# Shared-expert weight split moved from GpSimd to VectorE, with the last-tile schedule on ScalarE, TensorE and the DMA queue reordered

A Trainium2 kernel in raw Bass, reviewed for correctness before it was run.

## The reference

~~~python
import numpy as np
import jax
import jax.numpy as jnp
def _softmax(x, axis=-1):
    return jax.nn.softmax(x, axis=axis)
def _gelu(x):
    return jax.nn.gelu(x, approximate=True)
def _silu(x):
    return jax.nn.silu(x)
def _sigmoid(x):
    return jax.nn.sigmoid(x)
def _layernorm(x, axis=-1, eps=1e-05):
    m = jnp.mean(x, axis=axis, keepdims=True)
    v = jnp.var(x, axis=axis, keepdims=True)
    return (x - m) / jnp.sqrt(v + eps)
def _scatter_add(tgt, idx, src, axis=0):
    return tgt.at[idx].add(src)
def _segment_sum(src, seg, n):
    return jax.ops.segment_sum(src, seg, n)
kernel_name = 'mk_seq_postln_d1_jaxref_r4_8657d5'
def setup_inputs(seed: int=0):
    np.random.seed(seed)
    _w = jnp.asarray
    def _L0_attn_setup():
        import jax, jax.numpy as jnp
        import numpy as np
        H = 16
        EPS_DEN = 1e-06
        def _decay_scan(x, decay, init):
            xT = jnp.moveaxis(x, 2, 0)
            def step(s, xt):
                s = decay * s + xt
                return (s, s)
            _, ys = jax.lax.scan(step, init, xT)
            return jnp.moveaxis(ys, 0, 2)
        def _phi(z):
            return jax.nn.elu(z) + 1.0
        def _reference_tuple_inner(x, w_qkv, w_out, decay_param):
            B, T, Hid = x.shape
            D = Hid // H
            qkv = x @ w_qkv
            q, k, v = jnp.split(qkv, 3, axis=-1)
            def to_bhtd(t):
                return t.reshape(B, T, H, D).transpose(0, 2, 1, 3)
            q = _phi(to_bhtd(q))
            k = _phi(to_bhtd(k))
            v = to_bhtd(v)
            decay = jax.nn.sigmoid(decay_param).reshape(1, H, 1)
            init = jnp.zeros((B, H, D), dtype=x.dtype)
            running_kv = _decay_scan(k * v, decay, init)
            running_ksum = _decay_scan(k, decay, init)
            den = jnp.clip(jnp.sum(q * running_ksum, axis=-1, keepdims=True), EPS_DEN, None)
            out = q * running_kv / den
            out = out.transpose(0, 2, 1, 3).reshape(B, T, Hid) @ w_out
            new_kv = running_kv[:, :, -1, :]
            new_ksum = running_ksum[:, :, -1, :]
            return (out, new_kv, new_ksum)
        key = jax.random.key(seed)
        k1, k2, k3 = jax.random.split(key, 3)
        x = jax.random.normal(k1, (2, 1024, 512), dtype=jnp.float32)
        w_qkv = jax.random.normal(k2, (512, 1536), dtype=jnp.float32) * 0.02
        w_out = jax.random.normal(k3, (512, 512), dtype=jnp.float32) * 0.02
        decay_param = jnp.full((H,), 0.95, dtype=jnp.float32)
        return {'x': x, 'w_qkv': w_qkv, 'w_out': w_out, 'decay_param': decay_param}
    _L0_attn_in = _L0_attn_setup()
    def _L0_ffn_setup():
        import jax, jax.numpy as jnp
        import numpy as np
        E = 64
        K = 6
        CAP = 128
        SCALE = 1.0
        H = 512
        I = 192
        SI = I * 2
        B, S = (2, 256)
        def _moe(x, gate_w, gate_up_proj, down_proj, shared_gate_w, shared_up_w, shared_down_w):
            b, s, h = x.shape
            T = b * s
            xf = x.reshape(T, h)
            scores = jax.nn.softmax(xf @ gate_w.T, axis=-1)
            topk_w, topk_idx = jax.lax.top_k(scores, K)
            topk_w = topk_w * SCALE
            flat_e = topk_idx.reshape(-1)
            order = jnp.argsort(flat_e)
            sorted_e = flat_e[order]
            sorted_tok = (order // K).astype(jnp.int32)
            sorted_w = topk_w.reshape(-1)[order]
            counts = jnp.zeros((E,), jnp.int32).at[flat_e].add(1)
            offsets = jnp.cumsum(counts) - counts
            pos = jnp.arange(T * K, dtype=jnp.int32) - offsets[sorted_e]
            buf_tok = jnp.full((E, CAP), T, jnp.int32).at[sorted_e, pos].set(sorted_tok, mode='drop')
            buf_w = jnp.zeros((E, CAP), x.dtype).at[sorted_e, pos].set(sorted_w, mode='drop')
            xp = jnp.concatenate([xf, jnp.zeros((1, h), x.dtype)], axis=0)
            gx = xp[buf_tok]
            gu = jnp.einsum('ech,ehi->eci', gx, gate_up_proj)
            g, u = jnp.split(gu, 2, axis=-1)
            hid = jax.nn.silu(g) * u
            eo = jnp.einsum('eci,eih->ech', hid, down_proj) * buf_w[..., None]
            routed = jnp.zeros((T + 1, h), x.dtype).at[buf_tok.reshape(-1)].add(eo.reshape(-1, h))[:T]
            shared = jax.nn.silu(xf @ shared_gate_w.T) * (xf @ shared_up_w.T) @ shared_down_w.T
            return (routed + shared).reshape(b, s, h)
        key = jax.random.key(seed)
        ks = jax.random.split(key, 7)
        x = jax.random.normal(ks[0], (B, S, H), jnp.float32)
        gate_w = jax.random.normal(ks[1], (E, H), jnp.float32) * 0.02
        gate_up_proj = jax.random.normal(ks[2], (E, H, 2 * I), jnp.float32) * 0.02
        down_proj = jax.random.normal(ks[3], (E, I, H), jnp.float32) * 0.02
        shared_gate_w = jax.random.normal(ks[4], (SI, H), jnp.float32) * 0.02
        shared_up_w = jax.random.normal(ks[5], (SI, H), jnp.float32) * 0.02
        shared_down_w = jax.random.normal(ks[6], (H, SI), jnp.float32) * 0.02
        return dict(x=x, gate_w=gate_w, gate_up_proj=gate_up_proj, down_proj=down_proj, shared_gate_w=shared_gate_w, shared_up_w=shared_up_w, shared_down_w=shared_down_w)
    _L0_ffn_in = _L0_ffn_setup()
    _d = {'L0_attn_x': _L0_attn_in['x'], 'L0_attn_w_qkv': _L0_attn_in['w_qkv'], 'L0_attn_w_out': _L0_attn_in['w_out'], 'L0_attn_decay_param': _L0_attn_in['decay_param'], 'L0_ffn_gate_w': _L0_ffn_in['gate_w'], 'L0_ffn_gate_up_proj': _L0_ffn_in['gate_up_proj'], 'L0_ffn_down_proj': _L0_ffn_in['down_proj'], 'L0_ffn_shared_gate_w': _L0_ffn_in['shared_gate_w'], 'L0_ffn_shared_up_w': _L0_ffn_in['shared_up_w'], 'L0_ffn_shared_down_w': _L0_ffn_in['shared_down_w']}
    _x0 = _d['L0_attn_x']
    _d['L0_attn_x'] = jax.random.normal(jax.random.fold_in(jax.random.key(seed), 1), (1, 4096, 512), dtype=_x0.dtype)
    del _x0
    return _d
def reference(L0_attn_x, L0_attn_w_qkv, L0_attn_w_out, L0_attn_decay_param, L0_ffn_gate_w, L0_ffn_gate_up_proj, L0_ffn_down_proj, L0_ffn_shared_gate_w, L0_ffn_shared_up_w, L0_ffn_shared_down_w):
    def _L0_attn_ref(x, w_qkv, w_out, decay_param):
        import jax, jax.numpy as jnp
        import numpy as np
        H = 16
        EPS_DEN = 1e-06
        def _decay_scan(x, decay, init):
            xT = jnp.moveaxis(x, 2, 0)
            def step(s, xt):
                s = decay * s + xt
                return (s, s)
            _, ys = jax.lax.scan(step, init, xT)
            return jnp.moveaxis(ys, 0, 2)
        def _phi(z):
            return jax.nn.elu(z) + 1.0
        def _reference_tuple_inner(x, w_qkv, w_out, decay_param):
            B, T, Hid = x.shape
            D = Hid // H
            qkv = x @ w_qkv
            q, k, v = jnp.split(qkv, 3, axis=-1)
            def to_bhtd(t):
                return t.reshape(B, T, H, D).transpose(0, 2, 1, 3)
            q = _phi(to_bhtd(q))
            k = _phi(to_bhtd(k))
            v = to_bhtd(v)
            decay = jax.nn.sigmoid(decay_param).reshape(1, H, 1)
            init = jnp.zeros((B, H, D), dtype=x.dtype)
            running_kv = _decay_scan(k * v, decay, init)
            running_ksum = _decay_scan(k, decay, init)
            den = jnp.clip(jnp.sum(q * running_ksum, axis=-1, keepdims=True), EPS_DEN, None)
            out = q * running_kv / den
            out = out.transpose(0, 2, 1, 3).reshape(B, T, Hid) @ w_out
            new_kv = running_kv[:, :, -1, :]
            new_ksum = running_ksum[:, :, -1, :]
            return (out, new_kv, new_ksum)
        return _reference_tuple_inner(x, w_qkv, w_out, decay_param)[0]
    def _L0_ffn_ref(x, gate_w, gate_up_proj, down_proj, shared_gate_w, shared_up_w, shared_down_w):
        import jax, jax.numpy as jnp
        import numpy as np
        E = 64
        K = 6
        CAP = 128
        SCALE = 1.0
        H = 512
        I = 192
        SI = I * 2
        B, S = (2, 256)
        def _moe(x, gate_w, gate_up_proj, down_proj, shared_gate_w, shared_up_w, shared_down_w):
            b, s, h = x.shape
            T = b * s
            xf = x.reshape(T, h)
            scores = jax.nn.softmax(xf @ gate_w.T, axis=-1)
            topk_w, topk_idx = jax.lax.top_k(scores, K)
            topk_w = topk_w * SCALE
            flat_e = topk_idx.reshape(-1)
            order = jnp.argsort(flat_e)
            sorted_e = flat_e[order]
            sorted_tok = (order // K).astype(jnp.int32)
            sorted_w = topk_w.reshape(-1)[order]
            counts = jnp.zeros((E,), jnp.int32).at[flat_e].add(1)
            offsets = jnp.cumsum(counts) - counts
            pos = jnp.arange(T * K, dtype=jnp.int32) - offsets[sorted_e]
            buf_tok = jnp.full((E, CAP), T, jnp.int32).at[sorted_e, pos].set(sorted_tok, mode='drop')
            buf_w = jnp.zeros((E, CAP), x.dtype).at[sorted_e, pos].set(sorted_w, mode='drop')
            xp = jnp.concatenate([xf, jnp.zeros((1, h), x.dtype)], axis=0)
            gx = xp[buf_tok]
            gu = jnp.einsum('ech,ehi->eci', gx, gate_up_proj)
            g, u = jnp.split(gu, 2, axis=-1)
            hid = jax.nn.silu(g) * u
            eo = jnp.einsum('eci,eih->ech', hid, down_proj) * buf_w[..., None]
            routed = jnp.zeros((T + 1, h), x.dtype).at[buf_tok.reshape(-1)].add(eo.reshape(-1, h))[:T]
            shared = jax.nn.silu(xf @ shared_gate_w.T) * (xf @ shared_up_w.T) @ shared_down_w.T
            return (routed + shared).reshape(b, s, h)
        return _moe(x, gate_w, gate_up_proj, down_proj, shared_gate_w, shared_up_w, shared_down_w)
    x = L0_attn_x
    x = _layernorm(x + _L0_attn_ref(x, L0_attn_w_qkv, L0_attn_w_out, L0_attn_decay_param), axis=-1)
    x = _layernorm(x + _L0_ffn_ref(x, L0_ffn_gate_w, L0_ffn_gate_up_proj, L0_ffn_down_proj, L0_ffn_shared_gate_w, L0_ffn_shared_up_w, L0_ffn_shared_down_w), axis=-1)
    return x
_drawn_inputs = setup_inputs
def setup_inputs(seed=0):
    import zlib
    import numpy as np
    out = dict(_drawn_inputs(seed))
    spreads = {'L0_attn_decay_param': (0.949999988079071, 0.6)}
    factors = {'L0_attn_w_qkv': 8.0,
     'L0_attn_w_out': 8.0,
     'L0_ffn_gate_w': 8.0,
     'L0_ffn_gate_up_proj': 8.0,
     'L0_ffn_down_proj': 8.0}
    for name, (base, spread) in spreads.items():
        noise = np.random.default_rng([zlib.crc32(name.encode()), seed]).standard_normal(out[name].shape)
        drawn = base * np.exp(spread * noise) if base else spread * noise
        out[name] = jnp.asarray(drawn.astype(out[name].dtype))
    for name, factor in factors.items():
        out[name] = (out[name] * factor).astype(out[name].dtype)
    return out
~~~

## The kernel before

This version passed the check below.

Parts that the change does not touch are left out, as marked.

~~~python
from contextlib import ExitStack
import numpy as np
import concourse.bass as bass
from concourse import mybir
F32 = mybir.dt.float32
F32R = mybir.dt.float32r
BF16 = mybir.dt.bfloat16
U32 = mybir.dt.uint32
ALU = mybir.AluOpType
ACT = mybir.ActivationFunctionType
AX = mybir.AxisListType
P = 128
HEADS = 16
TOP_K = 6
CAP = 128
HALF = 32
BIG = 1 << 19
LOWEST, HIGHEST = -3.0e38, 3.0e38
EPS_NORM = 1e-5
EPS_DEN = 1e-6
class Map:
    def __init__(self, nc, start, end):
# ... lines 23 to 31 left out
def build(nc, x, x_t, w_qkv, w_out, decay_param, gate_t, w_gu, w_down, sg_t, su_t, sd_t, out):
    T, D = x.shape
    E, _, _, GU = w_gu.shape
    I = GU // 2
    SI = sg_t.shape[1]
    BT = 512
    NB = T // BT
    NJ = BT // P
    NT = T // P
    KC = D // P
    SC = SI // P
    IH = I // 2
    SLOTS = E * CAP
    HW = D // HEADS
    TAIL = 3
    EARLY = NB - TAIL
    NG, ND, NXG, AHEAD = 4, 3, 5, 3
    STEPS = NB * KC
    UNITS = 2 * SC + NJ // 2
    assert SC < NJ and KC == NJ and SI == GU and NB % 2 == 0
    x1_dram = nc.dram_tensor("x1_rows", (T, D + E), F32, kind="Internal").ap()
    x1t_dram = nc.dram_tensor("x1_turned", (NB, P, KC, BT), F32, kind="Internal").ap()
    acc_dram = [nc.dram_tensor(f"acc_rows{i}", (T, D), F32, kind="Internal").ap() for i in range(2)]
    table_dram = nc.dram_tensor("slot_table", (SLOTS, 1), U32, kind="Internal").ap()
# ... lines 56 to 66 left out
    FRING = 8
# ... lines 68 to 128 left out
    over_lo = Map(nc, lo_at, xs_at)
    su_hi = over_lo.place("su_hi", [P, KC, SI], F32R)
    su_lo = over_lo.place("su_lo", [P, KC, SI], F32R)
    sg_lo = over_lo.place("sg_lo", [P, KC, SI], F32R)
    hid_lo = over_lo.place("hid_lo", [P, SC, BT], F32R)
    over_hi = Map(nc, hi_at, lo_at)
    x1t_lo = over_hi.place("x1t_lo", [P, KC, BT], F32R)
    sg_hi = over_hi.place("sg_hi", [P, KC, SI], F32R)
    hid_hi = over_hi.place("hid_hi", [P, SC, BT], F32R)
    silu_s = over_hi.place("silu_s", [P, BT])
# ... lines 139 to 141 left out
    x1t_hi = Map(nc, x_at + 2 * half, x_at + 3 * half).place("x1t_hi", [P, KC, BT], F32R)
    sd_hi = Map(nc, x_at + half, x_at + 2 * half).place("sd_hi", [P, SC, D], F32R)
    sd_lo = Map(nc, x_at + 3 * half, x_at + 4 * half).place("sd_lo", [P, SC, D], F32R)
    shared_stage = Map(nc, both.at - 2 * 4 * (KC * GU + 2 * D), both.at)
    sg_stage = shared_stage.place("sg_stage", [P, KC, SI])
    su_stage = shared_stage.place("su_stage", [P, KC, SI])
    sd_stage = shared_stage.place("sd_stage", [P, SC, D])
    late = Map(nc, projected_end, kept_from)
    wgu_at += [late.at + 4 * i * KC * GU for i in range(NG - 2)]
# ... lines 151 to 172 left out
    NFA, NFB = 5, 4
# ... lines 174 to 180 left out
    NE, NEO = E, len(eo)
    PARTS = (1, 2, 0)
# ... lines 183 to 185 left out
    NSTAGE = len(stage_items)
    qkv_staged = {(c, n): m + 1 for m, (kind, c, n) in enumerate(stage_items) if kind == "qkv"}
    x_staged = {c: m + 1 for m, (kind, c, n) in enumerate(stage_items) if kind == "x"}
    FIRST_SPLITS = 5
    STAGED_FROM = {}
# ... lines 191 to 196 left out
    OUT = {(2, 2): 0, (3, 0): 1, (3, 1): 2, (3, 2): 3}
    DIVIDE = {(1, 0): 0, (1, 1): 1, (1, 2): 2, (2, 0): 3}
# ... lines 199 to 209 left out
    LAST = NT - NJ
    AMONG_LAST = 8
    done = AMONG_LAST
    COVER = 6
    BEFORE_EXPERTS = (COVER - 3, 2, 1)
# ... lines 215 to 225 left out
    SKIP, UNITS_LEFT = 5, TAIL * UNITS
# ... lines 227 to 236 left out
    NFIN = len(fin_order)
# ... lines 238 to 243 left out
                if n == max(last_fin(m - NFB), last_fin(m - NFA) if m >= NFA else 0)]
    assert all(any(m in loads_behind(n) for n in range(fin_no[block_order[m], 0])) for m in range(NFB, NB))
    eo_slot = [e % NEO for e in range(NE)]
    rows_take = {}
    with ExitStack() as ctx:
        def sem(name):
            return ctx.enter_context(nc.semaphore(name))
        def sems(name, n):
            return [sem(f"{name}{i}") for i in range(n)]
        banks = [ctx.enter_context(nc.psum_tensor(f"bank{i}", [P, 512], F32)) for i in range(8)]
        proj_ps, turn_ps, rows_ps, small_ps, count_ps = banks[0:3], banks[3], banks[4], banks[5], banks[7]
        send_ps = [banks[6], banks[4]]
        xg_ps, gu_ps, ht_ps, eo_ps = banks[3], banks[4:6], banks[6], banks[7]
        decay_in, gate_in, table_cleared, table_in = sem("decay_in"), sem("gate_in"), sem("table_cleared"), sem("table_in")
        shared_in = {name: sem(f"shared_in_{name}") for name in "gud"}
        stage_in, x_in, xres_in = sems("stage_in", NJ), sems("x_in", 2), sems("xres_in", 2)
        x1_out, acc_out, x1t_out, score_out = sems("x1_out", NJ), sems("acc_out", NJ), sems("x1t_out", 2), sems("score_out", 2)
        scattered = sem("scattered")
        gu_in, dn_in, xg_in, rows_added = sems("gu_in", NG), sems("dn_in", ND), sems("xg_in", NXG), sems("rows_added", 2)
        zeroed, x1t_in = sem("zeroed"), sem("x1t_in")
        fin_in, odd_in, fin_out = sems("fin_in", NFA), sems("odd_in", NFB), sems("fin_out", NFA)
        consts, x_lo_done, num_done = sem("consts"), sem("x_lo_done"), sem("num_done")
        eps_added, rstd_done, shift_done, shared_split = sem("eps_added"), sem("rstd_done"), sem("shift_done"), sem("shared_split")
        fin_mean_done, fin_var_done, fin_rstd_done, fin_shift_done = (
            sem("fin_mean_done"), sem("fin_var_done"), sem("fin_rstd_done"), sem("fin_shift_done"))
        stage_hi, x_hi_done, exp_decay, phi_parts = sem("stage_hi"), sem("x_hi_done"), sem("exp_decay"), sem("phi_parts")
        state_done, rden_hi_done, att_hi_done, applied = sem("state_done"), sem("rden_hi_done"), sem("att_hi_done"), sem("applied")
        x1t_done, e_route_done, score_done = sem("x1t_done"), sem("e_route_done"), sem("score_done")
        logits_done, neg_max_done = sem("logits_done"), sem("neg_max_done")
        shared_hi_done, x1t_hi_done, tanh_done, hid_hi_done, rows_copied = (
            sem("shared_hi_done"), sem("x1t_hi_done"), sem("tanh_done"), sem("hid_hi_done"), sem("rows_copied"))
        fin_squared, fin_applied = sem("fin_squared"), sem("fin_applied")
        xgt_hi_done, wgu_hi_done, tanh_e_done, hid_et_done, eo_done = (
            sem("xgt_hi_done"), sem("wgu_hi_done"), sem("tanh_e_done"), sem("hid_et_done"), sem("eo_done"))
        stage_lo, x_lo_first, decay_done = sem("stage_lo"), sem("x_lo_first"), sem("decay_done")
        phi_k_done, run_k_done, kv_done, run_kv_done = sem("phi_k_done"), sem("run_k_done"), sem("kv_done"), sem("run_kv_done")
        phi_q_done, qk_done, den_clipped, rden_done, rden_lo_done = (
            sem("phi_q_done"), sem("qk_done"), sem("den_clipped"), sem("rden_done"), sem("rden_lo_done"))
        div_done, att_lo_done, x1_added, stats_done, mv_done = (
            sem("div_done"), sem("att_lo_done"), sem("x1_added"), sem("stats_done"), sem("mv_done"))
        top_done, six_kept, six_replaced, any_done, r_sum_done = (
            sem("top_done"), sem("six_kept"), sem("six_replaced"), sem("any_done"), sem("r_sum_done"))
        placed_done, nearest_done, slot_done = sem("placed_done"), sem("nearest_done"), sem("slot_done")
        sd_split = sem("sd_split")
        x1t_lo_done, silu_done, hid_s_done, hid_lo_done, fin_joined, fin_added = (
            sem("x1t_lo_done"), sem("silu_done"), sem("hid_s_done"), sem("hid_lo_done"), sem("fin_joined"), sem("fin_added"))
        xgt_lo_done, wgu_lo_done, silu_e_done, hid_e_done = sem("xgt_lo_done"), sem("wgu_lo_done"), sem("silu_e_done"), sem("hid_e_done")
        k_mm, v_mm, q_mm, heads_mm, rden_mm, send_mm, out_mm = (
            sem("k_mm"), sem("v_mm"), sem("q_mm"), sem("heads_mm"), sem("rden_mm"), sem("send_mm"), sem("out_mm"))
        turn_mm, score_mm, before_mm, rest_mm = sem("turn_mm"), sem("score_mm"), sem("before_mm"), sem("rest_mm")
        g_mm, u_mm, down_mm = sem("g_mm"), sem("u_mm"), sem("down_mm")
        xgt_mm, gu_mm, ht_mm, eo_mm = sem("xgt_mm"), sem("gu_mm"), sem("ht_mm"), sem("eo_mm")
        C_IDENT, C_BEFORE, C_SUM, C_SEND, C_HALF, C_TOKEN, C_TABLE, C_ZEROS, C_PADS = 2, 10, 13, 22, 23, 24, 25, 26, 27
        freed = []
        for s in range(STEPS):
            freed += [(phi_parts, 2 * s + 1), (kv_done, s + 1), (phi_parts, 2 * s + 2)]
        for b in range(NB):
            for c in range(SC):
                freed += [(silu_done, SC * b + c + 1), (hid_s_done, SC * b + c + 1)]
            for j in range(NJ):
                rows_take[b, j] = len(freed)
                freed.append((rows_copied, NJ * b + j + 1) if b < EARLY else (fin_added, fin_no[b, j] + 1))
        def unit_take(b):
            return 3 * STEPS + b * (2 * SC + NJ)
        def x1_slot(i):
            return (NSTAGE + i) % NJ
        block = ctx.enter_context(nc.Block())
        @block.sync
        def _(sp):
# ... lines 313 to 336 left out
            def load_xres(b, j):
# ... lines 338 to 340 left out
                sp.dma_start(xres[i % 2][:, :], x[i * P:(i + 1) * P, :]).then_inc(xres_in[i % 2], 16)
            def load_gate_up(e):
                if e >= NG:
                    sp.wait_ge(gu_mm, e - NG + 1)
# ... lines 345 to 399 left out
            sp.dma_start(gate_sb[:, :, :], gate_t.rearrange("(k p) n -> p k n", p=P)).then_inc(gate_in, 16)
            sp.wait_ge(consts, C_TABLE)
            sp.dma_start(table_v, table_sb[:, :]).then_inc(table_cleared, 16)
            for it in range(NB):
                for c in range(KC):
                    step(it, c)
                    if (it, c) == (1, 0):
                        sp.dma_start(sg_stage[:, :, :], sg_t.rearrange("(k p) n -> p k n", p=P)).then_inc(shared_in["g"], 16)
                        sp.dma_start(su_stage[:, :, :], su_t.rearrange("(k p) n -> p k n", p=P)).then_inc(shared_in["u"], 16)
                        sp.dma_start(sd_stage[:, :, :], sd_t.rearrange("(k p) n -> p k n", p=P)).then_inc(shared_in["d"], 16)
                        sp.wait_ge(consts, C_ZEROS)
                    if it >= 1 and c == 1:
                        clear_sums(it - 1)
                    if it == 1 and c == 3:
                        clear_sums(NB - 1)
                    if (it, c) == (NB - 1, 0):
                        sp.wait_ge(q_mm, KC * (NB - 1))
                        for lane in range(2):
                            sp.wait_ge(x1t_out[lane], 16 * NJ // 2)
                        sp.dma_start(x1t_stage[:, :, :], x1t_dram[0]).then_inc(x1t_in, 16)
            load_xres(NB - 1, 0)
            load_xres(NB - 1, 1)
            sp.wait_ge(shared_split, 2)
            for e in range(2):
                load_gate_up(e)
            sp.wait_ge(num_done, STEPS)
            sp.wait_ge(qk_done, STEPS)
            sp.wait_ge(state_done, STEPS)
            for e in range(2, NG):
                load_gate_up(e)
            for e in range(2, ND):
                load_down(e)
            store_turned(LAST - 3)
            store_x1(LAST - 3)
            store_x1(LAST - 2)
            store_x1(LAST - 1)
            store_score(LAST - 4)
            store_turned(LAST - 2)
            store_score(LAST - 3)
            store_turned(LAST - 1)
            store_score(LAST - 2)
            load_xres(NB - 1, 2)
            load_xres(NB - 1, 3)
            store_score(LAST - 1)
            sp.wait_ge(sd_split, 1)
            for e in range(2):
                load_down(e)
            for i in range(LAST, NT):
                store_x1(i)
                store_turned(i)
                store_score(i)
            for lane in range(2):
                sp.wait_ge(x1t_out[lane], 16 * NT // 2)
            for lane in range(NJ):
                sp.wait_ge(x1_out[lane], 16 * NT // NJ)
                sp.wait_ge(acc_out[lane], 16 * NT // NJ)
            sp.wait_ge(scattered, 16 * TOP_K * NT)
            sp.dma_start(table_sb[:, :], table_v).then_inc(table_in, 16)
            for e in range(NE):
                if e + NG < NE:
                    load_gate_up(e + NG)
                if e and e - 1 + ND < NE:
                    load_down(e - 1 + ND)
            def load_sums(m):
                b = block_order[m]
                rows = slice(b * BT, (b + 1) * BT)
                if m >= NFB:
# ... lines 467 to 487 left out
        def _(act):
# ... lines 489 to 523 left out
            def apply(n, buf):
                act.wait_ge(shift_done, n + 1)
                i = n % len(mv)
                act.activation(buf, buf, ACT.Identity, bias=shift[i][:, 0:1], scale=rstd[i][:, 0:1]).then_inc(applied, 1)
# ... lines 528 to 533 left out
            def scale_score(i):
# ... lines 535 to 538 left out
                act.activation(score[i % 2][:, :], e_route[:, :], ACT.Copy, scale=r_sum[:, 0:1]).then_inc(score_done, 1)
            def apply_x1(i):
                apply(i, x1_sb[x1_slot(i)][:, :])
            def copy_turned(i):
                act.wait_ge(turn_mm, i + 1)
                if i >= 2:
# ... lines 545 to 552 left out
            def copy_logits(i):
# ... lines 554 to 564 left out
                act.activation(e_route[:, :], logits[:, 0:E], ACT.Exp, bias=neg_max[:, 0:1],
                               accum_out=e_sum[:, :]).then_inc(e_route_done, 1)
            def split_shared(n, name, hi, view):
                act.wait_ge(shared_in[name], 16)
                act.wait_ge(q_mm, KC * (NB - 1) + n + 2)
                act.copy(hi[:, :, :], view[:, :, :]).then_inc(shared_hi_done, 1)
            def split_x1t(b):
                act.wait_ge(x1t_in, 16 * (b + 1))
# ... lines 573 to 616 left out
            def step(it, c):
# ... lines 618 to 635 left out
                for i in ready:
                    apply_x1(i)
                if tile is not None:
                    copy_turned(tile)
                mix(it, c, 1)
                feature_parts(s, 1)
                act.wait_ge(run_k_done, s + 1)
                act.copy(state[:, c, 0:1], run_k[:, BT - 1:BT])
                act.wait_ge(run_kv_done, s + 1)
                act.copy(state[:, c, 1:2], run_kv[:, BT - 1:BT]).then_inc(state_done, 1)
                if it == 0:
                    for m in STAGED_FROM[c, 2]:
                        stage_split(m)
                split_att()
                if c == 0 and it:
                    rden_high(it - 1)
                if tile is not None:
                    copy_logits(tile)
                mix(it, c, 2)
            for k in range(2):
                split_x(0, k)
            for m in range(FIRST_SPLITS):
                stage_split(m)
            act.wait_ge(decay_in, 16)
            act.activation(decay[:, :], decay[:, :], ACT.Exp, scale=-1.0).then_inc(exp_decay, 1)
            for it in range(NB):
                for c in range(KC):
                    step(it, c)
                    if (it, c) == (NB - 1, 1):
                        split_shared(0, "u", su_hi, su_stage)
                    if (it, c) == (NB - 1, 2):
                        split_shared(1, "g", sg_hi, sg_stage)
                        split_x1t(0)
            apply_x1(LAST - 3)
            apply_x1(LAST - 2)
            copy_turned(LAST - 3)
            scale_score(LAST - 4)
            apply_x1(LAST - 1)
            copy_logits(LAST - 3)
            rden_high(NB - 1)
            unit()
            copy_turned(LAST - 2)
            scale_score(LAST - 3)
            divided[0] += 2
            split_att()
            copy_logits(LAST - 2)
            divided[0] += 2
            split_att()
            copy_turned(LAST - 1)
            scale_score(LAST - 2)
            unit()
            unit()
            copy_logits(LAST - 1)
            scale_score(LAST - 1)
            split_shared(2, "d", sd_hi, sd_stage)
            apply_x1(LAST)
            unit()
            copy_turned(LAST)
            apply_x1(LAST + 1)
            copy_logits(LAST)
            scale_score(LAST)
            unit()
            copy_turned(LAST + 1)
            apply_x1(LAST + 2)
            copy_logits(LAST + 1)
            scale_score(LAST + 1)
            unit()
            copy_turned(LAST + 2)
            apply_x1(LAST + 3)
            copy_logits(LAST + 2)
            scale_score(LAST + 2)
            unit()
            copy_turned(LAST + 3)
            copy_logits(LAST + 3)
            scale_score(LAST + 3)
            unit()
            def split_rows(e):
                act.wait_ge(xgt_mm, e + 1)
                if e >= 2:
                    act.wait_ge(gu_mm, e - 1)
                act.copy(xgt_hi[e % 2][:, :, :], xg_ps[:, :].rearrange("p (k s) -> p k s", k=KC)).then_inc(xgt_hi_done, 1)
            def split_expert(e):
                act.wait_ge(gu_in[e % NG], 16 * (e // NG + 1))
                if e >= 2:
                    act.wait_ge(gu_mm, e - 1)
                act.copy(wgu_hi[e % 2][:, :, :], wgu_buf[e % NG][:, :, :]).then_inc(wgu_hi_done, 1)
            def scale_rows(e):
                act.wait_ge(eo_mm, e + 1)
                if e >= NEO:
                    act.wait_ge(rows_added[e % 2], 16 * ((e - NEO) // 2 + 1))
                act.activation(eo[eo_slot[e]][:, :], eo_ps[:, :], ACT.Copy, scale=xg[e % NXG][:, D + e:D + e + 1]).then_inc(eo_done, 1)
            for _ in range(BEFORE_EXPERTS[0]):
                unit()
            act.wait_ge(rest_mm, NT)
            act.wait_ge(out_mm, NT)
# ... lines 731 to 796 left out
        def _(dve):
            def stage_split(m):
# ... lines 799 to 801 left out
                if kind == "qkv":
                    hi = wqkv_hi[:, 3 * c + n, :, :]
                    dve.tensor_tensor(wqkv_lo[:, 3 * c + n, :, :], buf[:, :].rearrange("p (k n) -> p k n", k=KC),
                                      hi.bitcast(F32), ALU.subtract).then_inc(stage_lo, 1)
                elif kind == "x":
                    dve.tensor_tensor(x_lo[0][:, c, :], buf[:, :], x_hi[0][:, c, :].bitcast(F32), ALU.subtract).then_inc(stage_lo, 1)
                else:
                    dve.tensor_tensor(wout_lo[:, c, :], buf[:, :], wout_hi[:, c, :].bitcast(F32), ALU.subtract).then_inc(stage_lo, 1)
            att_at, divided = [0], [0]
            def split_att():
                while att_at[0] < divided[0]:
# ... lines 813 to 817 left out
                    dve.tensor_tensor(att_lo[:, n % KC, :], num[n % len(num)][:, :], att_hi[:, n % KC, :].bitcast(F32),
                                      ALU.subtract).then_inc(att_lo_done, 1)
            def norm(n, buf):
                i = n % len(mv)
# ... lines 822 to 863 left out
            def rden_low(b):
# ... lines 865 to 867 left out
                low = rden_parts[HALF:HALF + HEADS, :]
                dve.tensor_tensor(low, send_ps[0][HALF:HALF + HEADS, :], low.bitcast(F32), ALU.subtract).then_inc(rden_lo_done, 1)
            def top(i):
                dve.wait_ge(logits_done, i + 1)
# ... lines 872 to 910 left out
            def split_x1t(b):
                if b == 0:
                    dve.wait_ge(q_mm, KC * (NB - 1) + 2)
                for k in range(KC):
                    dve.wait_ge(x1t_hi_done, KC * b + k + 1)
                    dve.tensor_tensor(x1t_lo[:, k, :], x1t_stage[:, k, :], x1t_hi[:, k, :].bitcast(F32),
                                      ALU.subtract).then_inc(x1t_lo_done, 1)
            def finish_tile(n):
                b, j = fin_order[n]
# ... lines 920 to 936 left out
            def unit():
                b, part = divmod(unit_at[0], UNITS)
                unit_at[0] += 1
                if part < 2 * SC:
# ... lines 941 to 949 left out
                    else:
# ... lines 951 to 958 left out
                        if b:
                            dve.wait_ge(down_mm, NJ * b)
                        dve.tensor_tensor(hid_lo[:, c, :], hid_s[:, :], hid_hi[:, c, :].bitcast(F32), ALU.subtract).then_inc(hid_lo_done, 1)
                elif part == 2 * SC and b + 1 < NB:
                    split_x1t(b + 1)
# ... lines 964 to 1020 left out
                if c == 0 and it:
                    rden_low(it - 1)
                if before_tile is not None:
                    place(before_tile)
                if tile is not None:
                    top(tile)
                mix(it, c, 2)
            for k in range(2):
                dve.wait_ge(x_hi_done, k + 1)
                dve.tensor_tensor(x_lo[0][:, k, :], x_stage[k][:, :], x_hi[0][:, k, :].bitcast(F32), ALU.subtract).then_inc(x_lo_first, 1)
            for m in range(FIRST_SPLITS):
                stage_split(m)
            dve.wait_ge(exp_decay, 1)
            dve.tensor_scalar(decay[:, :], decay[:, :], 1.0, None, ALU.add).then_inc(decay_done, 1)
            dve.wait_ge(decay_done, 1)
            dve.reciprocal(decay[:, :], decay[:, :]).then_inc(decay_done, 1)
            dve.memset(state[:, :, :], 0.0).then_inc(decay_done, 2)
            for it in range(NB):
                for c in range(KC):
                    step(it, c)
                    if (it, c) == (NB - 1, 2):
                        split_x1t(0)
            route(LAST - 4)
            sums(NB - 1, 0)
            place(LAST - 4)
            sums(NB - 1, 1)
            top(LAST - 3)
            route(LAST - 3)
            rden_low(NB - 1)
            unit()
            place(LAST - 3)
            divide(NB - 1, 0)
            divide(NB - 1, 1)
            top(LAST - 2)
            split_att()
            route(LAST - 2)
            divide(NB - 1, 2)
            divide(NB - 1, 3)
            place(LAST - 2)
            split_att()
            unit()
            unit()
            top(LAST - 1)
            route(LAST - 1)
            add_x1(LAST)
            place(LAST - 1)
            add_x1(LAST + 1)
            add_x1(LAST + 2)
            add_x1(LAST + 3)
            dve.wait_ge(shared_hi_done, 3)
            dve.tensor_tensor(sd_lo[:, :, :], sd_stage[:, :, :], sd_hi[:, :, :].bitcast(F32), ALU.subtract).then_inc(sd_split, 1)
            unit()
            top(LAST)
            route(LAST)
            place(LAST)
            unit()
            top(LAST + 1)
            route(LAST + 1)
            place(LAST + 1)
            unit()
            top(LAST + 2)
            route(LAST + 2)
            place(LAST + 2)
            unit()
            top(LAST + 3)
            route(LAST + 3)
            place(LAST + 3)
            unit()
            def split_rows(e):
                dve.wait_ge(xgt_hi_done, e + 1)
                if e >= 2:
                    dve.wait_ge(gu_mm, e - 1)
                dve.tensor_tensor(xgt_lo[e % 2][:, :, :], xg_ps[:, :].rearrange("p (k s) -> p k s", k=KC),
                                  xgt_hi[e % 2][:, :, :].bitcast(F32), ALU.subtract).then_inc(xgt_lo_done, 1)
            def split_expert(e):
                dve.wait_ge(wgu_hi_done, e + 1)
                dve.tensor_tensor(wgu_lo[e % NG][:, :, :], wgu_buf[e % NG][:, :, :], wgu_hi[e % 2][:, :, :].bitcast(F32),
                                  ALU.subtract).then_inc(wgu_lo_done, 1)
            for _ in range(BEFORE_EXPERTS[0]):
                unit()
# ... lines 1101 to 1145 left out
        def _(pool):
# ... lines 1147 to 1192 left out
            def norm(n):
                i = n % len(mv)
                pool.wait_ge(mv_done, n + 1)
                if n >= len(mv):
                    pool.wait_ge(applied, n - len(mv) + 1)
                pool.tensor_scalar(rstd[i][:, :], mv[i][:, 1:2], EPS_NORM, None, ALU.add).then_inc(eps_added, 1)
                pool.wait_ge(eps_added, n + 1)
                pool.tensor_tensor(rstd[i][:, :], rstd[i][:, :], minus_half[:, :], ALU.pow).then_inc(rstd_done, 1)
                pool.wait_ge(rstd_done, n + 1)
                pool.tensor_scalar(shift[i][:, :], mv[i][:, 0:1], rstd[i][:, 0:1], -1.0, ALU.mult, ALU.mult).then_inc(shift_done, 1)
            def mix(it, c, at):
                tile = out_at(it, c, at)
# ... lines 1205 to 1212 left out
                        table_dram, bass.IndirectOffsetOnAxis(slot_of[:, i, k:k + 1], 0), tokens[:, i:i + 1], None,
                        bounds_check=SLOTS - 1, oob_is_err=False).then_inc(scattered, 16)
            def step(it, c):
                before_tile = tile_of(it, c - 1)
                s = it * KC + c
                if it + 1 < NB:
                    b, n = it + 1, x_load_no(it + 1, c)
                    pool.wait_ge(x_hi_done, n + 1)
                    if b >= 2:
                        pool.wait_ge(q_mm, KC * (b - 1))
                    pool.tensor_tensor(x_lo[b % 2][:, c, :], x_stage[n % 2][:, :], x_hi[b % 2][:, c, :].bitcast(F32),
                                       ALU.subtract).then_inc(x_lo_done, 1)
                mix(it, c, 0)
                mix(it, c, 1)
                pool.wait_ge(phi_q_done, s + 1)
                pool.wait_ge(run_kv_done, s + 1)
                if s >= len(num):
                    pool.wait_ge(att_lo_done, s - len(num) + 1)
                pool.tensor_tensor(num[s % len(num)][:, :], phi_q[:, :], run_kv[:, :], ALU.mult).then_inc(num_done, 1)
                mix(it, c, 2)
                if before_tile is not None:
                    scatter(before_tile)
            def split_shared(n, name, hi, lo, view):
                pool.wait_ge(shared_hi_done, n + 1)
                pool.tensor_tensor(lo[:, :, :], view[:, :, :], hi[:, :, :].bitcast(F32), ALU.subtract).then_inc(shared_split, 1)
            for it in range(NB):
                for c in range(KC):
                    step(it, c)
                    if (it, c) == (NB - 1, 1):
                        split_shared(0, "u", su_hi, su_lo, su_stage)
                    if (it, c) == (NB - 1, 2):
                        split_shared(1, "g", sg_hi, sg_lo, sg_stage)
            scatter(LAST - 4)
            scatter(LAST - 3)
            scatter(LAST - 2)
            norm(LAST)
            norm(LAST + 1)
            scatter(LAST - 1)
            norm(LAST + 2)
            norm(LAST + 3)
            for i in range(LAST, NT):
                scatter(i)
            def gather(e):
                if e >= NXG:
                    pool.wait_ge(eo_done, e - NXG + 1)
                pool.indirect_dma_start(
                    xg[e % NXG][:, :], None, x1_dram, bass.IndirectOffsetOnAxis(table_sb[:, e:e + 1], 0),
                    bounds_check=T - 1, oob_is_err=False).then_inc(xg_in[e % NXG], 16)
            def add_rows(e):
                pool.wait_ge(eo_done, e + 1)
                if e >= 2:
                    pool.wait_ge(rows_added[e % 2], 16 * (e // 2))
                pool.indirect_dma_start(
                    acc_dram[e % 2], bass.IndirectOffsetOnAxis(table_sb[:, e:e + 1], 0), eo[eo_slot[e]][:, :], None,
# ... lines 1267 to 1305 left out
        def _(pe):
# ... lines 1307 to 1375 left out
            def count_rest(i):
                pe.wait_ge(placed_done, i + 1)
                pe.matmul(count_ps[:, 0:E], not_before[:, :], any_choice[i % 2][:, :], start=False, stop=True,
                          skip_group_check=True).then_inc(rest_mm, 1)
            def turn_x1(i):
                pe.wait_ge(applied, i + 1)
                pe.wait_ge(consts, C_IDENT)
# ... lines 1383 to 1392 left out
                elif i:
                    pe.wait_ge(logits_done, i)
                chain(small_ps[:, 0:E], [(x1t_sb[i % 2][:, k, :], gate_sb[:, k, :]) for k in range(KC)]).then_inc(score_mm, 1)
            def mix(it, c, at):
                part = divide_at(it, c, at)
                if part is not None:
                    spread(it - 1, part)
                tile = out_at(it, c, at)
                if tile:
                    out_rows(tile[0] * NJ + tile[1])
                if sums_at(it, c, at):
                    gated = tile_of(it, -1)
                    sums(it - 1, at, 0 if gated is None else gated + 1)
            unit_at = [0]
            def unit():
                b, part = divmod(unit_at[0], UNITS)
                unit_at[0] += 1
                if part < 2 * SC:
                    c = part // 2
                    take = unit_take(b) + part
                    cols = slice(c * P, (c + 1) * P)
                    w_hi, w_lo = (su_hi, su_lo) if part % 2 else (sg_hi, sg_lo)
                    pe.wait_ge(shared_split, 1 if part % 2 else 2)
                    pe.wait_ge(x1t_lo_done, KC * (b + 1))
                    pe.wait_ge(*freed[take - 3])
                    products = []
                    for k in range(KC):
                        products += three(w_hi[:, k, cols], w_lo[:, k, cols], x1t_hi[:, k, :], x1t_lo[:, k, :])
                    chain(proj_ps[take % 3][:, :], products).then_inc(u_mm if part % 2 else g_mm, 1)
                    return
                pair = (2 * (part - 2 * SC), 2 * (part - 2 * SC) + 1)
                pe.wait_ge(sd_split, 1)
                for late_chunk in (False, True):
                    for j in pair:
                        take = rows_take[b, j]
                        tok = slice(j * P, (j + 1) * P)
                        chunks = [SC - 1] if late_chunk else range(SC - 1)
                        if not late_chunk:
                            pe.wait_ge(*freed[take - 3])
                        pe.wait_ge(hid_lo_done, SC * b + (SC if late_chunk else SC - 1))
                        products = []
                        for c in chunks:
                            products += three(hid_hi[:, c, tok], hid_lo[:, c, tok], sd_hi[:, c, :], sd_lo[:, c, :])
                        mm = chain(proj_ps[take % 3][:, :], products, first=not late_chunk, final=late_chunk)
                        if late_chunk:
                            mm.then_inc(down_mm, 1)
            def step(it, c):
                tile, before_tile = tile_of(it, c), tile_of(it, c - 1)
                s = it * KC + c
                placed_tile = tile_of(it, c - 2)
                project(s, it, c, 0, k_mm)
                mix(it, c, 0)
                if placed_tile is not None:
                    count_rest(placed_tile)
                project(s, it, c, 1, v_mm)
                if tile is not None:
                    turn_x1(tile)
                mix(it, c, 1)
                project(s, it, c, 2, q_mm)
# ... lines 1452 to 1461 left out
            count_rest(LAST - 5)
            turn_x1(LAST - 3)
            sums(NB - 1, 0, LAST - 3)
            count_before(LAST - 4)
# ... lines 1466 to 1468 left out
            unit()
            turn_rden(NB - 1)
            count_before(LAST - 3)
            turn_x1(LAST - 2)
            count_rest(LAST - 3)
            spread(NB - 1, 0)
            spread(NB - 1, 1)
            gate(LAST - 2, 0)
            unit()
            spread(NB - 1, 2)
            spread(NB - 1, 3)
            count_before(LAST - 2)
            turn_x1(LAST - 1)
            count_rest(LAST - 2)
            unit()
            gate(LAST - 1, 0)
            out_rows(LAST)
            count_before(LAST - 1)
            out_rows(LAST + 1)
            count_rest(LAST - 1)
            out_rows(LAST + 2)
            out_rows(LAST + 3)
            unit()
            for i in range(LAST, NT):
                turn_x1(i)
                gate(i, 0)
                unit()
                count_before(i)
                count_rest(i)
            def turn_rows(e):
                pe.wait_ge(xg_in[e % NXG], 16 * (e // NXG + 1))
                if e:
                    pe.wait_ge(xgt_lo_done, e)
                for k in range(KC):
                    mm = pe.transpose(xg_ps[:, k * P:(k + 1) * P], xg[e % NXG][:, k * P:(k + 1) * P], ident[:, :])
                mm.then_inc(xgt_mm, 1)
            def down(e):
                pe.wait_ge(hid_et_done, e + 1)
                pe.wait_ge(dn_in[e % ND], 16 * (e // ND + 1))
                if e:
                    pe.wait_ge(eo_done, e)
                chain(eo_ps[:, :], [(hid_et[e % 2][:, k, :], wdn_buf[e % ND][:, k, :]) for k in range(2)]).then_inc(eo_mm, 1)
            for _ in range(BEFORE_EXPERTS[0] + BEFORE_EXPERTS[1]):
                unit()
            pe.wait_ge(x1t_done, NT)
            pe.wait_ge(slot_done, NT)
            pe.wait_ge(score_done, NT)
            turn_rows(0)
            for _ in range(BEFORE_EXPERTS[2]):
# ... lines 1518 to 1542 left out
def kernel(**inputs):
# ... lines 1544 to 1547 left out
    B, T, D = x.shape
# ... lines 1549 to 1562 left out
    aps = {name: nc.dram_tensor(name, v.shape, mybir.dt.from_np(v.dtype), kind="ExternalInput").ap()
           for name, v in arrays.items()}
    out = nc.dram_tensor("out", (B * T, D), F32, kind="ExternalOutput").ap()
# ... lines 1566 to 1569 left out
~~~

## The change

The low halves of the three shared-expert weights are now all computed on VectorE by one helper and counted by one semaphore, `shared_split`, which takes GpSimd out of that path. The gate weight is split before the up weight, because the first `unit()` multiplies by the gate weight. At the tail, TensorE turns tile i+1 before each shared unit, and ScalarE interleaves its copies, applies and score scaling to match. The first two expert gate/up loads move later in the SP queue, so the stores now placed before them no longer wait behind the split.

~~~diff
--- before.py
+++ after.py
@@ -262,9 +262,9 @@
         gu_in, dn_in, xg_in, rows_added = sems("gu_in", NG), sems("dn_in", ND), sems("xg_in", NXG), sems("rows_added", 2)
         zeroed, x1t_in = sem("zeroed"), sem("x1t_in")
         fin_in, odd_in, fin_out = sems("fin_in", NFA), sems("odd_in", NFB), sems("fin_out", NFA)
         consts, x_lo_done, num_done = sem("consts"), sem("x_lo_done"), sem("num_done")
-        eps_added, rstd_done, shift_done, shared_split = sem("eps_added"), sem("rstd_done"), sem("shift_done"), sem("shared_split")
+        eps_added, rstd_done, shift_done = sem("eps_added"), sem("rstd_done"), sem("shift_done")
         fin_mean_done, fin_var_done, fin_rstd_done, fin_shift_done = (
             sem("fin_mean_done"), sem("fin_var_done"), sem("fin_rstd_done"), sem("fin_shift_done"))
         stage_hi, x_hi_done, exp_decay, phi_parts = sem("stage_hi"), sem("x_hi_done"), sem("exp_decay"), sem("phi_parts")
         state_done, rden_hi_done, att_hi_done, applied = sem("state_done"), sem("rden_hi_done"), sem("att_hi_done"), sem("applied")
@@ -283,9 +283,9 @@
             sem("div_done"), sem("att_lo_done"), sem("x1_added"), sem("stats_done"), sem("mv_done"))
         top_done, six_kept, six_replaced, any_done, r_sum_done = (
             sem("top_done"), sem("six_kept"), sem("six_replaced"), sem("any_done"), sem("r_sum_done"))
         placed_done, nearest_done, slot_done = sem("placed_done"), sem("nearest_done"), sem("slot_done")
-        sd_split = sem("sd_split")
+        shared_split = sem("shared_split")
         x1t_lo_done, silu_done, hid_s_done, hid_lo_done, fin_joined, fin_added = (
             sem("x1t_lo_done"), sem("silu_done"), sem("hid_s_done"), sem("hid_lo_done"), sem("fin_joined"), sem("fin_added"))
         xgt_lo_done, wgu_lo_done, silu_e_done, hid_e_done = sem("xgt_lo_done"), sem("wgu_lo_done"), sem("silu_e_done"), sem("hid_e_done")
         k_mm, v_mm, q_mm, heads_mm, rden_mm, send_mm, out_mm = (
@@ -418,11 +418,8 @@
                             sp.wait_ge(x1t_out[lane], 16 * NJ // 2)
                         sp.dma_start(x1t_stage[:, :, :], x1t_dram[0]).then_inc(x1t_in, 16)
             load_xres(NB - 1, 0)
             load_xres(NB - 1, 1)
-            sp.wait_ge(shared_split, 2)
-            for e in range(2):
-                load_gate_up(e)
             sp.wait_ge(num_done, STEPS)
             sp.wait_ge(qk_done, STEPS)
             sp.wait_ge(state_done, STEPS)
             for e in range(2, NG):
@@ -433,16 +430,19 @@
             store_x1(LAST - 3)
             store_x1(LAST - 2)
             store_x1(LAST - 1)
             store_score(LAST - 4)
+            sp.wait_ge(shared_split, 2)
+            for e in range(2):
+                load_gate_up(e)
             store_turned(LAST - 2)
             store_score(LAST - 3)
             store_turned(LAST - 1)
             store_score(LAST - 2)
             load_xres(NB - 1, 2)
             load_xres(NB - 1, 3)
             store_score(LAST - 1)
-            sp.wait_ge(sd_split, 1)
+            sp.wait_ge(shared_split, 3)
             for e in range(2):
                 load_down(e)
             for i in range(LAST, NT):
                 store_x1(i)
@@ -661,11 +661,11 @@
             for it in range(NB):
                 for c in range(KC):
                     step(it, c)
                     if (it, c) == (NB - 1, 1):
-                        split_shared(0, "u", su_hi, su_stage)
+                        split_shared(0, "g", sg_hi, sg_stage)
                     if (it, c) == (NB - 1, 2):
-                        split_shared(1, "g", sg_hi, sg_stage)
+                        split_shared(1, "u", su_hi, su_stage)
                         split_x1t(0)
             apply_x1(LAST - 3)
             apply_x1(LAST - 2)
             copy_turned(LAST - 3)
@@ -688,25 +688,25 @@
             copy_logits(LAST - 1)
             scale_score(LAST - 1)
             split_shared(2, "d", sd_hi, sd_stage)
             apply_x1(LAST)
-            unit()
             copy_turned(LAST)
             apply_x1(LAST + 1)
+            unit()
             copy_logits(LAST)
-            scale_score(LAST)
-            unit()
             copy_turned(LAST + 1)
             apply_x1(LAST + 2)
+            scale_score(LAST)
+            unit()
             copy_logits(LAST + 1)
-            scale_score(LAST + 1)
-            unit()
             copy_turned(LAST + 2)
             apply_x1(LAST + 3)
+            scale_score(LAST + 1)
+            unit()
             copy_logits(LAST + 2)
+            copy_turned(LAST + 3)
             scale_score(LAST + 2)
             unit()
-            copy_turned(LAST + 3)
             copy_logits(LAST + 3)
             scale_score(LAST + 3)
             unit()
             def split_rows(e):
@@ -1039,14 +1039,19 @@
                 for c in range(KC):
                     step(it, c)
                     if (it, c) == (NB - 1, 2):
                         split_x1t(0)
+            def split_shared(n, hi, lo, view):
+                dve.wait_ge(shared_hi_done, n + 1)
+                dve.tensor_tensor(lo[:, :, :], view[:, :, :], hi[:, :, :].bitcast(F32), ALU.subtract).then_inc(shared_split, 1)
             route(LAST - 4)
+            split_shared(0, sg_hi, sg_lo, sg_stage)
             sums(NB - 1, 0)
             place(LAST - 4)
             sums(NB - 1, 1)
             top(LAST - 3)
             route(LAST - 3)
+            split_shared(1, su_hi, su_lo, su_stage)
             rden_low(NB - 1)
             unit()
             place(LAST - 3)
             divide(NB - 1, 0)
@@ -1066,10 +1071,9 @@
             place(LAST - 1)
             add_x1(LAST + 1)
             add_x1(LAST + 2)
             add_x1(LAST + 3)
-            dve.wait_ge(shared_hi_done, 3)
-            dve.tensor_tensor(sd_lo[:, :, :], sd_stage[:, :, :], sd_hi[:, :, :].bitcast(F32), ALU.subtract).then_inc(sd_split, 1)
+            split_shared(2, sd_hi, sd_lo, sd_stage)
             unit()
             top(LAST)
             route(LAST)
             place(LAST)
@@ -1231,18 +1235,11 @@
                 pool.tensor_tensor(num[s % len(num)][:, :], phi_q[:, :], run_kv[:, :], ALU.mult).then_inc(num_done, 1)
                 mix(it, c, 2)
                 if before_tile is not None:
                     scatter(before_tile)
-            def split_shared(n, name, hi, lo, view):
-                pool.wait_ge(shared_hi_done, n + 1)
-                pool.tensor_tensor(lo[:, :, :], view[:, :, :], hi[:, :, :].bitcast(F32), ALU.subtract).then_inc(shared_split, 1)
             for it in range(NB):
                 for c in range(KC):
                     step(it, c)
-                    if (it, c) == (NB - 1, 1):
-                        split_shared(0, "u", su_hi, su_lo, su_stage)
-                    if (it, c) == (NB - 1, 2):
-                        split_shared(1, "g", sg_hi, sg_lo, sg_stage)
             scatter(LAST - 4)
             scatter(LAST - 3)
             scatter(LAST - 2)
             norm(LAST)
@@ -1411,18 +1408,18 @@
                     c = part // 2
                     take = unit_take(b) + part
                     cols = slice(c * P, (c + 1) * P)
                     w_hi, w_lo = (su_hi, su_lo) if part % 2 else (sg_hi, sg_lo)
-                    pe.wait_ge(shared_split, 1 if part % 2 else 2)
+                    pe.wait_ge(shared_split, 2 if part % 2 else 1)
                     pe.wait_ge(x1t_lo_done, KC * (b + 1))
                     pe.wait_ge(*freed[take - 3])
                     products = []
                     for k in range(KC):
                         products += three(w_hi[:, k, cols], w_lo[:, k, cols], x1t_hi[:, k, :], x1t_lo[:, k, :])
                     chain(proj_ps[take % 3][:, :], products).then_inc(u_mm if part % 2 else g_mm, 1)
                     return
                 pair = (2 * (part - 2 * SC), 2 * (part - 2 * SC) + 1)
-                pe.wait_ge(sd_split, 1)
+                pe.wait_ge(shared_split, 3)
                 for late_chunk in (False, True):
                     for j in pair:
                         take = rows_take[b, j]
                         tok = slice(j * P, (j + 1) * P)
@@ -1487,12 +1484,14 @@
             out_rows(LAST + 1)
             count_rest(LAST - 1)
             out_rows(LAST + 2)
             out_rows(LAST + 3)
+            turn_x1(LAST)
             unit()
             for i in range(LAST, NT):
-                turn_x1(i)
                 gate(i, 0)
+                if i + 1 < NT:
+                    turn_x1(i + 1)
                 unit()
                 count_before(i)
                 count_rest(i)
             def turn_rows(e):
~~~

## The check

The check is the build for the chip, then a run in the instruction-level simulator with its race detector on. The run must end, and the outputs must be finite and agree with the reference within bounds. The ways it can end:

A. it passes
B. a data race: two accesses to the same memory (SBUF, PSUM or DRAM) that nothing orders, a PSUM bank conflict among them
C. a semaphore race: a wait that different increments can meet, or an increment or clear that is not ordered with a wait and can change what the wait sees
D. deadlock or hang: instructions wait on each other for ever, whether the build finds the cycle, the simulator stops, or the run times out
E. NaN or inf turns up in an output or on the way
F. wrong values: finite, but they differ from the reference by more than the check allows
G. a read of memory that was never written or still holds another tile's data, or an access out of bounds
H. the build refuses the kernel: no space, an operand or instruction that the hardware rules do not allow, or a check of the builder such as low-precision accumulation
I. the chip stops the program with an error

## The review, before the run

**Overlaid SBUF, ScalarE write of `sg_hi` (least trust).** `over_hi = Map(nc, hi_at, lo_at)` lays `x1t_lo`, `sg_hi`, `hid_hi` and `silu_s` over what its name and size say is `wqkv_hi`. That tensor is indexed `[:, 3 * c + n, :, :]`. One block is KC × 128 × 4 = 2048 bytes per partition, and twelve blocks make 24576.
- `x1t_lo` takes 4·512·4 = 8192 bytes, so it covers blocks 0–3.
- `sg_hi` takes 4·384·4 = 6144 bytes, at 8192..14336, so it covers blocks 4, 5 and 6.
- Blocks 4 and 5 are v and q of c=1. Block 6 is the k weight of c=2.

Two things support this map. `over_lo` adds up to exactly 24576 bytes (4 × 6144). VectorE's `split_x1t(0)` waits for `KC * (NB - 1) + 2`, which is what blocks 0–3 need.

The unchanged ScalarE helper waits `act.wait_ge(q_mm, KC * (NB - 1) + n + 2)`.
- Before: "u" had n=0. `su_hi` lies over the c=0 low weights, so +2 was enough. "g" had n=1 and waited for +3, so c=2 was finished before block 6 was overwritten.
- After: `split_shared(0, "g", sg_hi, sg_stage)` runs after step (NB-1,1) and waits only for +2. That proves c=0 and c=1 are finished and says nothing about c=2.

TensorE signals q of c=1 and then enters step (NB-1,2), where `project(s, it, c, 0, k_mm)` reads `wqkv_hi` block 6. Its bank wait is `freed[3*s-3]`, the k-phi of the previous step, which does not depend on the ScalarE copy.

In the other direction, ScalarE's visible waits before the copy include `run_k_done`, `run_kv_done` and `q_mm`, all for c=1. `copy_logits(tile)` needs a gate from the same TensorE step. None needs `k_mm` of c=2. The write of bytes 12288..14336 and the matmul reads are therefore unordered. The Trainium skill's architecture page says engines run in parallel and synchronise only through semaphores. If the copy lands first, the k projection for channels 256–383 of the last 512 tokens uses gate weights.

**`sg_lo`, `su_lo` on VectorE.** They overlay the c=2 and c=1 low weights. VectorE writes them after its whole step loop, which consumed the c=3 results. Safe.

**`su_hi`.** It overlays the c=0 low weights and now waits for +3. Safe.

**`shared_split` counts.** VectorE alone increments it, in order g, u, d to 1, 2, 3. TensorE waits 1 for gate, 2 for up and 3 for down. SP waits 2 before reusing the gate/up staging and 3 before the down loads. `shared_hi_done` follows the same order. Consistent.

**Deadlock.** VectorE's splits 0 and 1 need only ScalarE work from the step loop, and both come before its first `unit()`. SP's wait for 2 sits after the `LAST-1` x1 stores and `store_score(LAST - 4)`. VectorE's route to split 1 does not need the later loads. No cycle found.

**Tail order.** TensorE turns LAST, runs a unit, gates LAST, turns LAST+1, then runs a unit. ScalarE does `copy_turned(LAST)`, `apply_x1(LAST + 1)`, a unit, `copy_logits(LAST)`, `copy_turned(LAST + 1)`, which supplies each in time. `scale_score(i)` still precedes `copy_logits(i + 1)`. VectorE's order of `route` and `unit` agrees.

**Staging reuse.** Gate/up loads 0 and 1 start after both low splits, and each low split follows its high copy. Safe.

**Numerics, shapes, build rules.** The subtraction, shapes and dtypes are unchanged, and the operands are SBUF fp32 views as before. Nothing new for the builder to refuse.

If the detector missed the unordered pair, the result would be a pass if TensorE read block 6 in time.

A 5%, B 84%, C 2%, D 3%, E 1%, F 4%, G 0.5%, H 0.4%, I 0.1%

Forecast: B

## The result

The version failed with a data race.

~~~text
RaceCondition: Single-core race (core 0)
WRITE(sg_hi_147) without proper synchronization with prior op READ(wqkv_hi_74) which is PE instruction #1766, but this WRITE is only synchronized with PE instructions through #1763.
Prior Instruction I-11739 :  PE Matmult out=[dt.float32@bank0_set:[[512, 128], [1, 512]]] in=[dt.float32r@x_lo1_81_set:[[2048, 128], [1, 512]], dt.float32r@wqkv_hi_74_set+3072:[[6144, 128], [1, 128]]] start_tensor_calc=False stop_tensor_calc=False tile_size=(128, 128) tile_position=(0, 0) 
Current Instruction I-2016 : ACT TensorCopy wait:S[q_mm]>=30 out=[dt.float32r@sg_hi_147_set:[[1536, 128], [1, 1536]]] in=[dt.float32@sg_stage_156_set:[[1536, 128], [1, 1536]]]  update:S[shared_hi_done]++1
~~~

## The repair

A later version passed the same check. Against the failing version:

~~~diff
--- before.py
+++ after.py
@@ -656,21 +656,21 @@
                 split_x(0, k)
             for m in range(FIRST_SPLITS):
                 stage_split(m)
             act.wait_ge(decay_in, 16)
             act.activation(decay[:, :], decay[:, :], ACT.Exp, scale=-1.0).then_inc(exp_decay, 1)
             for it in range(NB):
                 for c in range(KC):
                     step(it, c)
                     if (it, c) == (NB - 1, 1):
-                        split_shared(0, "g", sg_hi, sg_stage)
+                        split_shared(0, "u", su_hi, su_stage)
                     if (it, c) == (NB - 1, 2):
-                        split_shared(1, "u", su_hi, su_stage)
+                        split_shared(1, "g", sg_hi, sg_stage)
                         split_x1t(0)
             apply_x1(LAST - 3)
             apply_x1(LAST - 2)
             copy_turned(LAST - 3)
             scale_score(LAST - 4)
             apply_x1(LAST - 1)
             copy_logits(LAST - 3)
             rden_high(NB - 1)
             unit()
@@ -1034,29 +1034,29 @@
             dve.tensor_scalar(decay[:, :], decay[:, :], 1.0, None, ALU.add).then_inc(decay_done, 1)
             dve.wait_ge(decay_done, 1)
             dve.reciprocal(decay[:, :], decay[:, :]).then_inc(decay_done, 1)
             dve.memset(state[:, :, :], 0.0).then_inc(decay_done, 2)
             for it in range(NB):
                 for c in range(KC):
                     step(it, c)
                     if (it, c) == (NB - 1, 2):
                         split_x1t(0)
-            def split_shared(n, hi, lo, view):
-                dve.wait_ge(shared_hi_done, n + 1)
+            def split_shared(hi_done, hi, lo, view):
+                dve.wait_ge(shared_hi_done, hi_done)
                 dve.tensor_tensor(lo[:, :, :], view[:, :, :], hi[:, :, :].bitcast(F32), ALU.subtract).then_inc(shared_split, 1)
             route(LAST - 4)
-            split_shared(0, sg_hi, sg_lo, sg_stage)
+            split_shared(2, sg_hi, sg_lo, sg_stage)
             sums(NB - 1, 0)
             place(LAST - 4)
             sums(NB - 1, 1)
             top(LAST - 3)
             route(LAST - 3)
-            split_shared(1, su_hi, su_lo, su_stage)
+            split_shared(2, su_hi, su_lo, su_stage)
             rden_low(NB - 1)
             unit()
             place(LAST - 3)
             divide(NB - 1, 0)
             divide(NB - 1, 1)
             top(LAST - 2)
             split_att()
             route(LAST - 2)
             divide(NB - 1, 2)
@@ -1066,19 +1066,19 @@
             unit()
             unit()
             top(LAST - 1)
             route(LAST - 1)
             add_x1(LAST)
             place(LAST - 1)
             add_x1(LAST + 1)
             add_x1(LAST + 2)
             add_x1(LAST + 3)
-            split_shared(2, sd_hi, sd_lo, sd_stage)
+            split_shared(3, sd_hi, sd_lo, sd_stage)
             unit()
             top(LAST)
             route(LAST)
             place(LAST)
             unit()
             top(LAST + 1)
             route(LAST + 1)
             place(LAST + 1)
             unit()
~~~

## Which parts matter

Each of these was run through the same check:

- only the part of the repair at lines 665 to 667 (from `split_shared(0, "g", sg_hi, sg_stage)`) of the failing version: passed the check
- only the part of the repair at lines 1043 to 1047 (from `def split_shared(n, hi, lo, view):`) of the failing version: failed with a data race, as before
- only the part of the repair at lines 1053 to 1053 (from `split_shared(1, su_hi, su_lo, su_stage)`) of the failing version: failed with a data race, as before
- only the part of the repair at lines 1075 to 1075 (from `split_shared(2, sd_hi, sd_lo, sd_stage)`) of the failing version: failed with a data race, as before

## Why

**The fault.** The change swapped two calls on ScalarE. After step (NB-1, 1) it now runs `split_shared(0, "g", sg_hi, sg_stage)`, and the up weight moves to the second place. The helper's wait on `q_mm` takes its count from the position n and not from the tensor: `act.wait_ge(q_mm, KC * (NB - 1) + n + 2)`. With T = 4096, NB = 8 and KC = 4, so n = 0 waits for 28 + 2 = 30, the `S[q_mm]>=30` of the message. `q_mm` rises once per step, so 30 means the q projections of c=0 and c=1 of the last block are done.

**The overlap.** `sg_hi` is placed by `over_hi` behind `x1t_lo`.
- `x1t_lo` is 4·512 = 2048 elements per partition. `sg_hi` is 4·384 = 1536, so it spans elements 2048 to 3584 of that region.
- `wqkv_hi` has a row of 6144 elements, which is twelve blocks of 512. The message's read at `wqkv_hi_74_set+3072` is the start of block 6.
- `[:, 3 * c + n, :, :]` makes block 6 the k weight of c=2. It fills elements 3072 to 3584, the last third of `sg_hi`.

The message names the address `wqkv_hi` + 3072. The start of `over_hi` relative to `wqkv_hi` is in lines left out, but the reported overlap agrees with the two starting together.

**The order of events.** TensorE finishes q of c=1, `q_mm` reaches 30, and TensorE goes on to step (7, 2). There `project(s, it, c, 0, k_mm)` runs the matmul chain that reads block 6. The reported read uses `x_lo1` (7 % 2 = 1) and writes `bank0`. That fits s = 30, where take 90 modulo 3 is 0. ScalarE passes its wait of 30 after its own step (7, 1) and copies the gate weight over the same bytes. Nothing orders the copy after those reads: "this WRITE is only synchronized with PE instructions through #1763", while the read is #1766.

**What the repair does.** Lines 665 to 667 put "u" back first and "g" second. `su_hi` comes first in `over_lo`, on the c=0 low weights by its size, so a wait of 30 covers it. The gate copy now has n = 1 and waits for 31, which is q of c=2. TensorE starts and completes matmuls in program order, so k of c=2 is done by then. This is a real ordering, not a silenced check. That part alone passed.

**What has nothing to do with it.** The VectorE edits at lines 1043 to 1047, 1053 and 1075 each left the race as before, since none touches the ScalarE copy. They renumber the VectorE waits so that the gate's low half asks for `shared_hi_done` 2.

That wait is right on its face once "g" comes second, yet the passing part went without it: VectorE's split 0 still waited for 1. The likely reason is that VectorE runs `split_x1t(0)` first and waits there on `x1t_hi_done`. ScalarE signals that from its own `split_x1t(0)`, placed after the gate copy. The ScalarE lines are partly left out, so this is an inference.

Lines 1053 and 1075 on their own would also ask the old helper for 3 and 4. ScalarE makes three `shared_hi_done` increments, so 4 never comes. The race was reported first, so those two runs say nothing more about these waits.

**Not settled.** No run shows the values that would follow without the detector.

## On a chip

The fault could do harm on a chip. The code leaves the ScalarE copy and the TensorE reads of block 6 unordered, and the Trainium skill's page "Trainium Architecture — The Big Picture" says engines run in parallel and synchronise only through semaphores. If the copy landed first, the k projection of channels 256 to 383 for the last 512 tokens would use gate weights; whether it lands in time was not run.

## The review in hindsight

The review was right in letter and in cause. The deciding step was to turn byte sizes into blocks of `wqkv_hi`: "Blocks 4 and 5 are v and q of c=1. Block 6 is the k weight of c=2." It then set that against the wait, whose threshold comes from n and not from the tensor: "waits only for +2. That proves c=0 and c=1 are finished and says nothing about c=2."

It also looked for other waits that could have ordered the two, `freed[3*s-3]` on TensorE and `run_k_done` and `run_kv_done` on ScalarE, before calling the pair unordered. The tool's offset of 3072 elements is byte 12288, the start of the range the review named.

It had to infer that `over_hi` starts where `wqkv_hi` does, because the placement is left out. It said so and gave two supports.

## What to carry to other kernels

When calls to a helper are reordered, check every wait whose threshold is computed from the position: here `n + 2` protected whatever lay under the destination, and a different destination needed a different count. For each buffer laid over another, work out in bytes which slices of the old tensor it covers and which semaphore value proves their last use on each engine that touches them. The Trainium skill's page "Trainium Architecture — The Big Picture" says engines run in parallel unless a semaphore orders them, so a wait that is one step short leaves the other engine free to be in the next step.
